# A change to a kernel

A Trainium2 kernel in raw Bass. Each change is traced through the code before it is run; then its result is given, and at the end why.

## The inputs

From the reference program:

~~~python
kernel_name = 'mk_metaformer_d1_conv_nhwc512_r4_04e763'
~~~

The reference program's inputs, by name, type and shape:

~~~text
x: float32 [4, 32, 49, 128]
L0_conv_Wq: float32 [128, 128]
L0_conv_Wk: float32 [128, 128]
L0_conv_Wv: float32 [128, 128]
L0_conv_Wp: float32 [128, 128]
L0_conv_bp: float32 [128]
L0_conv_wq: float32 []
L0_conv_wk: float32 []
L0_conv_wv: float32 []
L0_conv_wa: float32 []
L0_conv_wp: float32 []
L0_ffn_Wg: float32 [128, 8]
L0_ffn_W1: float32 [8, 128, 512]
L0_ffn_b1: float32 [8, 512]
L0_ffn_W2: float32 [8, 512, 128]
L0_ffn_b2: float32 [8, 128]
~~~

## The kernel

This version passes the check below. Parts that the changes do not touch are left out, as marked.

~~~python
from contextlib import ExitStack
import concourse.bass as bass
from concourse import mybir
ALU = mybir.AluOpType
ACT = mybir.ActivationFunctionType
AX = mybir.AxisListType
F32 = mybir.dt.float32
BF16 = mybir.dt.bfloat16
F32R = mybir.dt.float32r
I32 = mybir.dt.int32
F16 = mybir.dt.float16
class Steps:
    def __init__(self, engine, semaphore):
        self.engine, self.semaphore, self.base, self.count = engine, semaphore, 0, 0
# ... lines 15 to 20 left out
def metaformer_block(nc, x, Wq, Wk, Wv, Wp, bp, lif_w, Wg, W1, b1, W2, b2, out):
    T, B, N, C = x.shape
    TB = T * B
    E, _, HID = W1.shape
    HB = HID // 128
    HEADS = 8
    D = C // HEADS
# ... lines 28 to 30 left out
    TOK = TB * N
    TILES = TOK // 128
    R = 7
    G = TILES // R
    SB = 8
    BLOCKS = TB // SB
    BC = SB * N
    LAG = 3
# ... lines 39 to 41 left out
    W = R * 128
    GATE_CUTS = [0, 7, 15, 23, 30, 36, 39, 42, 45, TILES]
    GR = max(b - a for a, b in zip(GATE_CUTS, GATE_CUTS[1:]))
    BT = BLOCKS // T
    CHOOSE_FROM = 11
    SHARE1_AT = 10
# ... lines 48 to 50 left out
    ROWS = 256
    SENDING = 5
    HALVES = ROWS // 128
    CAP = TOK + ROWS
    PIECES = 2 * TOK // ROWS + E - 1
    PIECES += -PIECES % 4
    PAYLOAD = C + 2
    SKIPPED = 2.0 ** 20
    COUNTS = -(-TOK // ROWS)
    assert 2 * TOK % ROWS == 0
# ... lines 61 to 66 stand in the diff
    GATES = len(GATED)
    def tiles(phase, g):
        return GATED[g] if phase else (R * g, R * g + R)
# ... lines 70 to 74 left out
    def sent_until(g):
        return 16 * 2 * sum(GATED[i][1] - GATED[i][0] for i in range(g % SENDING, g, SENDING))
# ... lines 77 to 79 left out
    norm2_slot = {g: norm2_block(g) + LAG + 1 for g in range(GATES)}
    END = max(norm2_slot.values()) + 2
    share1_slot = {}
# ... lines 83 to 88 stand in the diff
        return [g for g in range(GATES) if norm2_slot[g] + behind == slot]
# ... lines 90 to 108 left out
    norm_rank = {x: i for i, x in enumerate(norm_order)}
    item_rank, ring = {}, {}
    for s in range(-1, END):
# ... lines 112 to 117 stand in the diff
            return ctx.enter_context(nc.sbuf_tensor(name, shape, dt))
# ... lines 119 to 125 stand in the diff
        spikes = [sb(f"spikes{i}", [128, 3, SB, NPAD], BF16) for i in range(2)]
        H_all = sb("H_all", [128, 3, 4, SB, N])
        H = [H_all[:, i] for i in range(3)]
# ... lines 129 to 136 left out
        VY = sb("VY", [128, BT, BC])
# ... lines 138 to 141 left out
        identf = sb("identf", [128, 128])
# ... lines 143 to 160 left out
        W2_s = sb("W2_s", [128, E, HB, C])
        b1r = sb("b1r", [E * HB, 128])
        b1c = sb("b1c", [128, E * HB])
        b2b = sb("b2b", [128, E, C])
        rank = sb("rank", [128, E])
        score = sb("score", [128, TILES, 2])
        XG = [sb(f"XG{i}", [128, GR, PAYLOAD]) for i in range(SENDING)]
        w1_high = [sb(f"w1_high{i}", [128, HID], F32R) for i in range(2)]
        w1_low = [sb(f"w1_low{i}", [128, HID], F32R) for i in range(2)]
        rows_high = [sb(f"rows_high{i}", [128, ROWS], F32R) for i in range(2)]
        rows_low = [sb(f"rows_low{i}", [128, ROWS], F32R) for i in range(2)]
        pad_rows = sb("pad_rows", [128, HALVES, PAYLOAD])
# ... lines 173 to 178 left out
        before = sb("before", [128, 128], BF16)
        all_ones = sb("all_ones", [128, 128], BF16)
        filled = sb("filled", [128, E])
        place = [sb(f"place{i}", [128, 2, GR], I32) for i in range(SENDING)]
        upto = sb("upto", [128, E, E])
        region = sb("region", [128, E])
        counts_at = sb("counts_at", [128, COUNTS])
        piece_no = sb("piece_no", [128, PIECES])
        count1 = sb("count1", [128, 5, E])
        piece_rank = sb("piece_rank", [128, PIECES])
        piece_f = sb("piece_f", [128, 2, PIECES])
        piece_expert = sb("piece_expert", [128, PIECES], I32)
        piece_start = sb("piece_start", [128, PIECES], I32)
        region_end = sb("region_end", [128, E], I32)
        rows_in = [sb(f"rows_in{i}", [128, HALVES, PAYLOAD]) for i in range(DEEP)]
# ... lines 194 to 211 stand in the diff
        by_token = nc.dram_tensor("by_token", (2 * TOK, C), F32, kind="Internal").ap()
# ... lines 213 to 215 left out
        ffn_in = sem("ffn_in")
        w1_in = sem("w1_in")
# ... lines 218 to 223 left out
        w_turned = sem("w_turned")
# ... lines 225 to 230 left out
        token_ready = sem("token_ready")
        xn_ready = sem("xn_ready")
        xt_turned = sem("xt_turned")
        ring_done = sem("ring_done")
        ring_copied = sem("ring_copied")
# ... lines 236 to 241 left out
        y_copied = sem("y_copied")
# ... lines 243 to 248 left out
        osp_ready = sem("osp_ready")
        osp_turned = sem("osp_turned")
        res_added = sem("res_added")
# ... lines 252 to 257 stand in the diff
        share1_ready = sem("share1_ready")
# ... lines 259 to 262 left out
        first_ready = sem("first_ready")
        filled_ready = sem("filled_ready")
        ranked = sem("ranked")
        place_ready = sem("place_ready")
        scattered = [sem(f"scattered{i}") for i in range(SENDING)]
        region_ready = sem("region_ready")
        pieces_ready = sem("pieces_ready")
        padded = sem("padded")
        piece_in = [sem(f"piece_in{i}") for i in range(DEEP)]
        piece_read = sem("piece_read")
        piece_turned = sem("piece_turned")
        piece_copied = sem("piece_copied")
        w1_set = sem("w1_set")
        w2_set = sem("w2_set")
        up_done = sem("up_done")
        gelu_done = sem("gelu_done")
        down_done = sem("down_done")
        rows_ready = sem("rows_ready")
        rows_taken = sem("rows_taken")
        rows_sent = [sem(f"rows_sent{i}") for i in range(DEEP)]
# ... lines 283 to 288 left out
        def _(sp):
# ... lines 290 to 302 left out
            sp.wait_ge(rows_padded, 16)
            def reshape_y(i):
                block = y_rows[i * YROWS:i * YROWS + YROWS, :]
                sp.wait_ge(y_copied, i + 1)
                with nc.allow_non_contiguous_dma(reason="a channel's tokens of one image"):
                    sp.dma_start(block[0:BC, :].rearrange("r c -> (r c)").rearrange("(b c n) -> c b n", b=SB, n=N),
                                 y_cols[i % 2][:]).then_inc(y_out[i % 2], 16)
                sp.wait_ge(y_out[i % 2], 16 * (i // 2 + 1))
# ... lines 311 to 338 stand in the diff
            for g in range(G):
                sp.dma_start(shares[g], by_token_v[:, R * g:R * g + R]).then_inc(shares_in[g], 16)
            for g in range(G):
                sp.wait_ge(out_ready, g + 1)
                sp.dma_start(out_v[:, R * g:R * g + R, :], X[:, R * g:R * g + R, :]).then_inc(stored, 16)
            sp.wait_ge(stored, 16 * G)
        @block.gpsimd
        def _(pool):
# ... lines 347 to 376 left out
            pool.memset(chosen[:], 0.0).then_inc(consts, 1)
# ... lines 378 to 398 stand in the diff
                pool.sem_inc(rows_taken, 1)
                for a in range(HALVES):
# ... lines 401 to 406 stand in the diff
            with nc.allow_non_contiguous_dma(reason="a column of biases"):
                for i, w in enumerate((Wq, Wk, Wv, Wp)):
# ... lines 409 to 419 left out
            def normalise(phase, g):
# ... lines 421 to 423 left out
                elif g >= SENDING:
                    act.wait_ge(scattered[g % SENDING], sent_until(g))
                k0, k1 = tiles(phase, g)
                for n in range(k0, k1):
                    dst = XG[g % SENDING][:, n - k0, 0:C] if phase else XN[:, n - k0, :]
                    m = nc.scalar.activation(dst, X[:, n, :], ACT.Identity, scale=ln[:, phase, 5, n:n + 1],
                                             bias=ln[:, phase, 1, n:n + 1])
                m.then_inc(xn_ready, 1)
            def copy_item(item):
# ... lines 433 to 439 stand in the diff
                                         ACT.Copy).then_inc(ring_copied, 1)
                    return
                slot = b + (LAG if w == 3 else 0)
# ... lines 443 to 469 left out
            def copy_y(i):
# ... lines 471 to 473 left out
                nc.scalar.activation(y_cols[i % 2][:].rearrange("p b n -> p (b n)"), PS[:, Y_BANK, 0:BC],
                                     ACT.Copy, scale=D ** -0.5).then_inc(y_copied, 1)
            def gate_exponents():
# ... lines 477 to 483 stand in the diff
                    act.wait_ge(w_turned, 1)
                    nc.scalar.activation(wT[:].rearrange("p a c -> p (a c)"), PS[:, 0, :],
                                         ACT.Copy).then_inc(w_ready, 1)
# ... lines 487 to 489 left out
                for it in ring[slot][0][:1]:
                    copy_item(it)
                if 1 <= slot <= BLOCKS:
# ... lines 493 to 537 stand in the diff
                for r in range(R):
                    n = R * g + r
                    m = nc.scalar.activation(shares[g][:, r, 1, :], shares[g][:, r, 1, :], ACT.Copy,
# ... lines 541 to 543 left out
        def _(v):
# ... lines 545 to 548 left out
            def chain(ins):
                steps.wait(do(ins))
# ... lines 551 to 559 left out
                    norm_mark["sum"] = do(v.tensor_tensor(l[:, 0, :], s[:, 1, :], s[:, 4, :], ALU.add))
# ... lines 561 to 703 left out
                    gate_mark["place"] = do(v.tensor_tensor(
                        t, small[:, 0:n, :], filled[:].unsqueeze(1).to_broadcast([128, n, E]), ALU.add))
# ... lines 706 to 731 left out
            def gate_stage(slot, point):
                for g in gate_group(slot, 1):
                    rank_rows(g, point)
                for g in range(G):
                    if slot == share1_slot[g] and point == SHARE1_AT:
# ... lines 737 to 742 stand in the diff
                for stage in range(6):
# ... lines 744 to 774 left out
            def split_wp():
# ... lines 776 to 778 left out
                chain(v.tensor_tensor(wres[:, 0, :], WpT, wpT[:, 0, :], ALU.subtract))
                chain(v.tensor_copy(wpT[:, 1, :], wres[:, 0, :]))
# ... lines 781 to 786 stand in the diff
            prepare_states()
            v.wait_ge(consts, NCONST)
# ... lines 789 to 794 stand in the diff
                    h, cur = H[slot % 3], slice(lo, hi)
                    last = ("qkv", 3, slot - LAG, 0) if slot >= LAG else ("qkv", 2, slot, 0)
                    v.wait_ge(ring_copied, item_rank[last] + 1)
# ... lines 798 to 830 left out
                    if slot >= LAG:
# ... lines 832 to 835 left out
                        if slot >= BLOCKS:
                            v.wait_ge(osp_ready, ob + 1)
# ... lines 838 to 843 left out
                    split_wp()
# ... lines 845 to 920 stand in the diff
                rows = X[:, R * g:R * g + R, :]
# ... lines 922 to 927 left out
                v.tensor_tensor(rows, rows, shares[g][:, :, 1, :], ALU.add).then_inc(out_ready, 1)
        @block.tensor
        def _(pe):
# ... lines 931 to 934 left out
            m.then_inc(w_turned, 1)
            pe.matmul(PS[:, GATE_BANK, 0:E], ones[:], Wg_s[:], start=True, stop=True).then_inc(wg_summed, 1)
            pe.wait_ge(w_ready, 1)
# ... lines 938 to 945 stand in the diff
                    k0, k1 = (k - first for k in turn_cuts(w, b)[c])
                    pe.wait_ge(xn_ready, norm_rank[w, b] + 1)
                    for r in range(k0, k1):
                        m = pe.transpose(bank[:, (r - k0) * 128:(r - k0) * 128 + 128], XN[:, r, :], identf[:])
                    m.then_inc(ring_done, 1)
                    if item == last_turn(w, b):
                        pe.wait_ge(ring_done, n + 1)
# ... lines 953 to 987 left out
            def query(i):
                pe.wait_ge(kv_masked, i + 1)
                if i:
                    pe.wait_ge(y_copied, i)
# ... lines 992 to 995 left out
            def turn_out(g):
# ... lines 997 to 1002 stand in the diff
# ... lines 1003 to 1006 left out
            def logits1(g):
                pe.wait_ge(wg_split, 1)
# ... lines 1009 to 1014 stand in the diff
# ... lines 1015 to 1017 left out
                m.then_inc(share1_done, 1)
# ... lines 1019 to 1031 left out
            def count_before(g):
# ... lines 1033 to 1035 left out
                for r in range(n):
# ... lines 1037 to 1042 stand in the diff
                for phase, g in norms(slot):
# ... lines 1044 to 1050 left out
                if 1 <= slot <= BLOCKS:
                    key_value(slot - 1)
# ... lines 1053 to 1105 stand in the diff
_INS = ["x", "L0_conv_Wq", "L0_conv_Wk", "L0_conv_Wv", "L0_conv_Wp", "L0_conv_bp", "lif_w", "L0_ffn_Wg",
# ... lines 1107 to 1124 left out
~~~

## The check

Each version is built for the chip and then run in the instruction-level simulator with its race detector on. The run must end, and the outputs must be finite and agree with the reference within bounds. A version can fail by a data race, a semaphore race, a deadlock, NaN or inf, wrong values, a read of memory that it has not written, or a refusal by the build. The simulator fills memory that was never written with NaN and refuses most reads of bytes that still belong to an earlier tile. The race detector takes semaphore waits and drains, with what follows from them, as order. Queue order serves between TensorE's matmuls and transposes, except in the row-tile case below; on another engine it does not order a compute instruction's write after an earlier compute instruction's read, whatever the distance. It also counts as data races, when nothing orders them, two engines on one PSUM bank and 32-partition quadrant, reads included; two matmuls from different row tiles of one tiling mode into one bank and quadrant; and two Pool instructions in which different Q7 cores both read or both write the same 16 partitions, the cores being counted from each operand's start partition. A wait on an engine's compute instruction covers its earlier compute instructions. Most reads of SBUF or PSUM bytes last written under another tensor's name are refused, padding included.

## Change 1, to the kernel above

~~~diff
--- before.py
+++ after.py
@@ -61,6 +61,20 @@
     AHEAD = 2
     DEEP = 4
     assert PIECES % DEEP == 0
+    EARLY_GATES = 4
+    EARLY = -(-(2 * 128 * GATE_CUTS[EARLY_GATES] - E * (ROWS - 1)) // ROWS)
+    B1_SLOT = 4
+    W1_FROM = 11
+    PAD_AT = 15
+    STEP_AT = {(16, 20): 0, (17, 9): 1, (17, 15): 2, (17, 21): 3, (18, 9): 4, (18, 15): 5, (18, 21): 6,
+               (19, 9): 7, (19, 15): 8, (19, 21): 9}
+    ONE_BANK = 12
+    def turn_bank(j):
+        return 7 if j >= ONE_BANK and j % 2 else 0
+    def down_bank(j):
+        return 6 if j >= ONE_BANK and j % 2 else 1
+    def steps_in(slot):
+        return [k for (at, point), k in STEP_AT.items() if at == slot]
     x_v = x.rearrange("t b n c -> (t b n) c").rearrange("(k p) c -> p k c", p=128)
     out_v = out.rearrange("t b n c -> (t b n) c").rearrange("(k p) c -> p k c", p=128)
     GATED = list(zip(GATE_CUTS[:-1], GATE_CUTS[1:]))
@@ -83,6 +97,7 @@
     for g in range(G):
         share1_slot[g] = min(s for s in range(END) if s > norm1_slot[g] and s not in share1_slot.values()
                              and s not in norm2_slot.values())
+    assert B1_SLOT not in share1_slot.values() and B1_SLOT not in norm2_slot.values()
     assert all(share1_slot[(GATED[g][1] - 1) // R] < norm2_slot[g] for g in range(GATES))
     assert all(norm2_slot[g] < norm2_slot[g + 1] for g in range(GATES - 1))
     def gate_group(slot, behind):
@@ -112,6 +127,11 @@
         ring[s] = ring_items(s)
         for it in ring[s][0] + ring[s][1]:
             item_rank[it] = len(item_rank)
+    RING, KVT_BANK, KV_BANK, Y_BANK, GATE_BANK, OUT_BANK, UP_BANK = 0, 2, 3, 5, 6, 7, 2
+    slot_items = {s: sum(len(ring[i][0] + ring[i][1]) for i in range(-1, s)) for s in range(-1, END)}
+    TAIL_ITEMS = [item_rank[it] for s in range(BLOCKS, END) for it in ring[s][0] + ring[s][1]]
+    def ring_bank(n):
+        return OUT_BANK if n in TAIL_ITEMS else RING + n % 2
     ctx = ExitStack()
     with ctx:
         def sb(name, shape, dt=F32):
@@ -119,7 +139,6 @@
         def sem(name):
             return ctx.enter_context(nc.semaphore(name))
         PS = ctx.enter_context(nc.psum_tensor("PS", [128, 8, 512], F32))
-        RING, KVT_BANK, KV_BANK, Y_BANK, GATE_BANK, OUT_BANK = 0, 2, 3, 5, 6, 7
         X = sb("X", [128, TILES, C])
         XN = sb("XN", [128, R, C])
         xT = sb("xT", [128, TOK])
@@ -194,18 +213,20 @@
         target = [sb(f"target{i}", [128, HALVES], I32) for i in range(DEEP)]
         lneps1 = sb("lneps1", [128, 1])
         lneps2 = sb("lneps2", [128, 1])
-        gelu_first = sb("gelu_first", [128, 1])
+        done256 = sb("done256", [128, E + 1])
+        early_upto = sb("early_upto", [128, E])
         hid = [sb(f"hid{i}", [128, HB, ROWS]) for i in range(2)]
         w2_now = [sb(f"w2_now{i}", [128, HB * C])[:] for i in range(2)]
         rows_out = [osp[:].bitcast(F32)[:, i * ROWS:(i + 1) * ROWS].rearrange("p (a c) -> p a c", a=HALVES)
                     for i in range(DEEP)]
-        spare = VY[:].rearrange("p n b -> p (n b)")
+        spare = xT[:, E * HID:TOK]
         passed = spare[:, 0:2 * PIECES * E].rearrange("p (k j e) -> p k j e", k=2, e=E)
         tally = spare[:, 2 * PIECES * E:2 * PIECES * E + E * COUNTS].rearrange("p (e m) -> p e m", e=E)
-        W1_s = H_all[:].rearrange("p i w s n -> p (i w s n)")[:, 0:E * HID].rearrange("p (e h) -> p e h", e=E)
+        W1_s = xT[:, 0:E * HID].rearrange("p (e h) -> p e h", e=E)
+        spare_h = H_all[:].rearrange("p i w s n -> p (i w s n)")
         y_rows = nc.dram_tensor("y_rows", (BLOCKS * YROWS, C), F16, kind="Internal").ap()
         shares = ([xT[:, i * 2 * W:(i + 1) * 2 * W] for i in range(3)]
-                  + [W1_s.rearrange("p e h -> p (e h)")[:, i * 2 * W:(i + 1) * 2 * W] for i in range(2)]
+                  + [spare_h[:, i * 2 * W:(i + 1) * 2 * W] for i in range(2)]
                   + [W2_s[:].rearrange("p e b c -> p (e b c)")[:, i * 2 * W:(i + 1) * 2 * W] for i in range(2)])
         shares = [a.rearrange("p (n k c) -> p n k c", k=2, c=C) for a in shares]
         by_expert = nc.dram_tensor("by_expert", (E * CAP + ROWS, PAYLOAD), F32, kind="Internal").ap()
@@ -252,6 +273,8 @@
         logits_done = sem("logits_done")
         gate_in = sem("gate_in")
         gate_scaled = sem("gate_scaled")
+        b1_turned = sem("b1_turned")
+        b1_copied = sem("b1_copied")
         wg_summed = sem("wg_summed")
         wg_split = sem("wg_split")
         share1_done = sem("share1_done")
@@ -311,28 +334,46 @@
                 if i >= 2:
                     sp.wait_ge(hy_used, i - 1)
                 sp.dma_start_transpose(y_turned[i % 2][:], block).then_inc(y_back[i % 2], 16)
-            for i in range(BLOCKS):
+            def load_w1(part):
+                last = (E * HID - 1) // BC
+                sp.wait_ge(ring_done, item_rank["qkv", 2, last, 0] + 1)
+                sp.wait_ge(share1_done, (E * HID - 1) // W + 1)
+                sp.dma_start(W1_s[:, 2 * part:2 * part + 2], W1[2 * part:2 * part + 2].rearrange("e c h -> c e h")
+                             ).then_inc(w1_in, 16)
+            def fetch(j):
+                start = sp.value_load(piece_start[0:1, j:j + 1], min_val=0, max_val=E * CAP)
+                sp.wait_ge(piece_read, j + 1)
+                sp.dma_start(rows_in[j % DEEP][:], by_expert[bass.ds(start, ROWS), :]
+                             .rearrange("(p a) c -> p a c", a=HALVES)).then_inc(piece_in[j % DEEP], 16)
+            def scattered_until(groups):
+                for i in range(SENDING):
+                    last = max((g for g in range(groups) if g % SENDING == i), default=None)
+                    if last is not None:
+                        sp.wait_ge(scattered[i], sent_until(last + SENDING))
+            for i in range(BLOCKS - 1):
                 reshape_y(i)
-            sp.wait_ge(osp_ready, BLOCKS)
-            sp.dma_start(W1_s, W1.rearrange("e c h -> c e h")).then_inc(w1_in, 16)
+                if 0 <= i - W1_FROM < 4:
+                    load_w1(i - W1_FROM)
+            sp.wait_ge(pieces_ready, 1)
+            scattered_until(EARLY_GATES)
+            for j in range(DEEP):
+                fetch(j)
+            reshape_y(BLOCKS - 1)
+            for j in range(DEEP, PAD_AT):
+                fetch(j)
             sp.wait_ge(region_ready, 1)
             pad_src = pad_rows[:]
             for e in range(E // 2):
                 end = sp.value_load(region_end[0:1, e:e + 1], min_val=e * CAP, max_val=e * CAP + TOK)
                 sp.dma_start(by_expert[bass.ds(end, ROWS), :].rearrange("(p a) c -> p a c", a=HALVES),
                              pad_src).then_inc(padded, 16)
-            sp.wait_ge(pieces_ready, 1)
-            first_starts = [sp.value_load(piece_start[0:1, j:j + 1], min_val=0, max_val=E * CAP) for j in range(DEEP)]
+            for j in range(PAD_AT, EARLY):
+                fetch(j)
+            sp.wait_ge(pieces_ready, 2)
             sp.wait_ge(padded, 16 * (E + 1))
-            for i in range(SENDING):
-                last = max(g for g in range(GATES) if g % SENDING == i)
-                sp.wait_ge(scattered[i], sent_until(last + SENDING))
-            for j in range(PIECES):
-                start = (first_starts[j] if j < DEEP else
-                         sp.value_load(piece_start[0:1, j:j + 1], min_val=0, max_val=E * CAP))
-                sp.wait_ge(piece_read, j + 1)
-                sp.dma_start(rows_in[j % DEEP][:], by_expert[bass.ds(start, ROWS), :]
-                             .rearrange("(p a) c -> p a c", a=HALVES)).then_inc(piece_in[j % DEEP], 16)
+            scattered_until(GATES)
+            for j in range(EARLY, PIECES):
+                fetch(j)
             for b in range(DEEP):
                 sp.wait_ge(rows_sent[b], 16 * HALVES * (PIECES // DEEP))
             sp.wait_ge(down_done, PIECES + AHEAD)
@@ -378,21 +419,9 @@
             m = steps.mark(pool.memset(pad_rows[:], 0.0))
             steps.wait(m)
             pool.memset(pad_rows[:, :, C:C + 1], SKIPPED).then_inc(consts, 1)
-            def scatter(g):
-                pool.wait_ge(place_ready, 2 * g + 2)
-                pool.wait_ge(first_ready, g + 1)
-                pool.wait_ge(token_ready, g + 1)
-                pool.wait_ge(xn_ready, norm_rank[1, g] + 1)
-                for r in range(GATED[g][1] - GATED[g][0]):
-                    for k in range(2):
-                        pool.indirect_dma_start(by_expert, bass.IndirectOffsetOnAxis(
-                            ap=place[g % SENDING][:, k, r:r + 1], axis=0), XG[g % SENDING][:, r, :], None).then_inc(scattered[g % SENDING], 16)
-            for slot in range(-1, END):
-                for g in gate_group(slot, 1):
-                    scatter(g)
             last_row = pool.alloc_register("last_row")
             pool.reg_mov(last_row, 2 * TOK - 1)
-            for j in range(PIECES):
+            def send(j):
                 b = j % DEEP
                 pool.wait_ge(piece_read, DEEP + j + 1)
                 pool.wait_ge(rows_ready, AHEAD + j + 1)
@@ -401,6 +430,25 @@
                     pool.indirect_dma_start(by_token, bass.IndirectOffsetOnAxis(
                         ap=target[b][:, a:a + 1], axis=0), rows_out[b][:, a, :], None,
                         bounds_check=last_row, oob_is_err=False).then_inc(rows_sent[b], 16)
+            def scatter(g, sent_at={}):
+                pool.wait_ge(place_ready, 2 * g + 2)
+                pool.wait_ge(first_ready, g + 1)
+                pool.wait_ge(token_ready, g + 1)
+                pool.wait_ge(xn_ready, norm_rank[1, g] + 1)
+                for r in range(GATED[g][1] - GATED[g][0]):
+                    for j, at in sent_at.items():
+                        if at == r:
+                            send(j)
+                    for k in range(2):
+                        pool.indirect_dma_start(by_expert, bass.IndirectOffsetOnAxis(
+                            ap=place[g % SENDING][:, k, r:r + 1], axis=0), XG[g % SENDING][:, r, :], None).then_inc(scattered[g % SENDING], 16)
+            for slot in range(-1, END):
+                for g in gate_group(slot, 1):
+                    steps_now = [k - 1 for k in steps_in(slot - 1)[-1:] + steps_in(slot)[:-1] if k]
+                    n = GATED[g][1] - GATED[g][0]
+                    scatter(g, {j: 1 + i * (n - 1) // len(steps_now) for i, j in enumerate(steps_now)})
+            for j in range(max(STEP_AT.values()) - 1, PIECES):
+                send(j)
         NCONST = 13
         @block.scalar
         def _(act):
@@ -433,7 +481,7 @@
                 kind, w, b, c = item
                 n = item_rank[item]
                 act.wait_ge(ring_done, n + 1)
-                bank = PS[:, RING + n % 2, :]
+                bank = PS[:, ring_bank(n), :]
                 if kind == "turn":
                     k0, k1 = turn_cuts(w, b)[c]
                     nc.scalar.activation(xT[:, 128 * k0:128 * k1], bank[:, 0:128 * (k1 - k0)],
@@ -477,7 +525,30 @@
                 act.wait_ge(gate_scaled, 2)
                 nc.scalar.activation(below[:], below[:], ACT.Exp).then_inc(gate_exp, 1)
                 nc.scalar.activation(below2[:, 1], below2[:, 0], ACT.Exp).then_inc(gate_exp, 1)
-                nc.scalar.activation(gelu_first[:], lneps1[:], ACT.Gelu)
+            def expert_on_act(j):
+                return act.value_load(piece_expert[0:1, j:j + 1], min_val=0, max_val=E - 1)
+            def gelu(j):
+                b = j % 2
+                e = expert_on_act(j)
+                act.wait_ge(down_done, j + 1)
+                for hb in range(HB):
+                    act.wait_ge(up_done, HB * (j + AHEAD) + hb + 1)
+                    nc.scalar.activation(hid[b][:, hb, :], PS[:, UP_BANK + hb, 0:ROWS], ACT.Gelu,
+                                         bias=b1c[:, bass.ds(e * HB + hb, 1)]).then_inc(gelu_done, 1)
+            def set_w2(j):
+                b = j % 2
+                if j in (0, EARLY):
+                    act.wait_ge(pieces_ready, 2 if j else 1)
+                e = expert_on_act(j)
+                act.wait_ge(down_done, j + 1)
+                nc.scalar.activation(w2_now[b],
+                                     W2_s[:].rearrange("p e b c -> p (e b c)")[:, bass.ds(e * HB * C, HB * C)],
+                                     ACT.Copy).then_inc(w2_set, 1)
+            def piece_on_act(j):
+                if j == 0:
+                    act.wait_ge(b1_copied, 1)
+                set_w2(j)
+                gelu(j)
             for slot in range(-1, END):
                 if slot < 0:
                     spread(0, 0)
@@ -493,45 +564,34 @@
                     mask_kv(slot - 1)
                 for it in ring[slot][0][1:]:
                     copy_item(it)
+                late_steps = steps_in(slot) if slot > BLOCKS else []
+                for k in late_steps[:1]:
+                    piece_on_act(k)
                 if slot >= 0:
                     for x_ in norms(slot):
                         spread(*x_)
                 if 1 <= slot <= BLOCKS:
                     copy_y(slot - 1)
+                for k in late_steps[1:2]:
+                    piece_on_act(k)
                 if slot >= 0:
                     for x_ in norms(slot):
                         normalise(*x_)
                 for it in ring[slot][1]:
                     copy_item(it)
-            act.wait_ge(region_ready, 1)
-            for e in range(E // 2, E):
-                end = act.value_load(region_end[0:1, e:e + 1], min_val=e * CAP, max_val=e * CAP + TOK)
-                act.dma_start(by_expert[bass.ds(end, ROWS), :].rearrange("(p a) c -> p a c", a=HALVES),
-                              pad_rows[:]).then_inc(padded, 16)
-            act.dma_start(by_expert[E * CAP:E * CAP + ROWS, :].rearrange("(p a) c -> p a c", a=HALVES),
-                          pad_rows[:]).then_inc(padded, 16)
+                for k in late_steps[2:] if slot > BLOCKS else steps_in(slot):
+                    piece_on_act(k)
+            for j in range(max(STEP_AT.values()) + 1, PIECES):
+                piece_on_act(j)
+                if j == PAD_AT - DEEP:
+                    act.wait_ge(region_ready, 1)
+                    for e in range(E // 2, E):
+                        end = act.value_load(region_end[0:1, e:e + 1], min_val=e * CAP, max_val=e * CAP + TOK)
+                        act.dma_start(by_expert[bass.ds(end, ROWS), :].rearrange("(p a) c -> p a c", a=HALVES),
+                                      pad_rows[:]).then_inc(padded, 16)
+                    act.dma_start(by_expert[E * CAP:E * CAP + ROWS, :].rearrange("(p a) c -> p a c", a=HALVES),
+                                  pad_rows[:]).then_inc(padded, 16)
             gate_exponents()
-            def expert_on_act(j):
-                return act.value_load(piece_expert[0:1, j:j + 1], min_val=0, max_val=E - 1)
-            def gelu(j, b):
-                e = expert_on_act(j)
-                act.wait_ge(down_done, j + 1)
-                for hb in range(HB):
-                    act.wait_ge(up_done, HB * (j + AHEAD) + hb + 1)
-                    nc.scalar.activation(hid[b][:, hb, :], PS[:, hb, 0:ROWS], ACT.Gelu,
-                                         bias=b1c[:, bass.ds(e * HB + hb, 1)]).then_inc(gelu_done, 1)
-            def set_w2(j, b):
-                e = expert_on_act(j)
-                act.wait_ge(down_done, j + 1)
-                nc.scalar.activation(w2_now[b],
-                                     W2_s[:].rearrange("p e b c -> p (e b c)")[:, bass.ds(e * HB * C, HB * C)],
-                                     ACT.Copy).then_inc(w2_set, 1)
-            act.wait_ge(pieces_ready, 1)
-            set_w2(0, 0)
-            for j in range(PIECES):
-                gelu(j, j % 2)
-                if j < PIECES - 1:
-                    set_w2(j + 1, (j + 1) % 2)
             act.wait_ge(shares_ready, 1)
             for g in range(G):
                 act.wait_ge(shares_in[g], 16)
@@ -737,6 +797,11 @@
                         first_share(g)
                 for g in gate_group(slot, 0):
                     choose(g, point - CHOOSE_FROM)
+                if (slot, point) in STEP_AT:
+                    piece_step(STEP_AT[slot, point])
+                if slot == B1_SLOT and point == SHARE1_AT:
+                    v.wait_ge(b1_turned, 1)
+                    v.tensor_copy(b1c[:], PS[:, GATE_BANK, 0:E * HB]).then_inc(b1_copied, 1)
             def first_norm():
                 v.wait_ge(x_in[0], 16)
                 row_stats(range(R))
@@ -781,6 +846,101 @@
                 chain(v.tensor_tensor(wres[:, 1, :], wres[:, 0, :], wpT[:, 1, :], ALU.subtract))
                 v.tensor_copy(wpT[:, 2, :], wres[:, 1, :]).then_inc(wp_split, 1)
                 v.wait_ge(wp_split, 1)
+            def set_up(j, b):
+                e = v.value_load(piece_expert[0:1, j:j + 1], min_val=0, max_val=E - 1)
+                w1 = W1_s.rearrange("p e h -> p (e h)")[:, bass.ds(e * HID, HID)]
+                v.wait_ge(up_done, HB * (j + 1))
+                v.tensor_copy(w1_high[b % 2][:], w1).then_inc(w1_set, 1)
+                if j >= AHEAD:
+                    rows_up(j, b)
+                v.wait_ge(w1_set, 2 * j + 1)
+                v.tensor_tensor(w1_low[b % 2][:], w1, w1_high[b % 2][:].bitcast(F32), ALU.subtract).then_inc(w1_set, 1)
+                if j >= AHEAD:
+                    rows_down(j, b)
+            def rows_up(j, b):
+                v.wait_ge(piece_turned, j + 1)
+                v.tensor_copy(rows_high[b % 2][:], PS[:, turn_bank(j), 0:ROWS]).then_inc(piece_copied, 1)
+            def rows_down(j, b):
+                v.wait_ge(piece_copied, 2 * j + 1)
+                v.tensor_tensor(rows_low[b % 2][:], PS[:, turn_bank(j), 0:ROWS], rows_high[b % 2][:].bitcast(F32),
+                                ALU.subtract).then_inc(piece_copied, 1)
+            def set_target(j, b, n):
+                v.wait_ge(piece_turned, j + 1)
+                if not (isinstance(n, int) and n == 0):
+                    v.wait_ge(rows_sent[b], 16 * HALVES * n)
+                v.scalar_tensor_tensor(target[b][:], rows_in[b][:, :, C + 1], piece_rank[:, j:j + 1],
+                                       rows_in[b][:, :, C], ALU.not_equal, ALU.add).then_inc(piece_read, 1)
+            def add_b2(j, b):
+                e = v.value_load(piece_expert[0:1, j:j + 1], min_val=0, max_val=E - 1)
+                v.wait_ge(down_done, AHEAD + j + 1)
+                b2_e = b2b[:].rearrange("p e c -> p (e c)")[:, bass.ds(e * C, C)]
+                v.tensor_tensor(rows_out[b], PS[:, down_bank(j), 0:ROWS].rearrange("p (a c) -> p a c", a=HALVES),
+                                b2_e.unsqueeze(1).to_broadcast([128, HALVES, C]), ALU.add).then_inc(rows_ready, 1)
+            def next_piece(j):
+                set_up(j + AHEAD, (j + AHEAD) % DEEP)
+                add_b2(j, j % DEEP)
+                set_target(j + AHEAD, (j + AHEAD) % DEEP, (j + AHEAD) // DEEP)
+            def piece_step(k):
+                if k == 0:
+                    v.wait_ge(w1_in, 16 * 4)
+                    for j in range(AHEAD):
+                        set_up(j, j)
+                    for j in range(AHEAD):
+                        rows_up(j, j)
+                        rows_down(j, j)
+                        set_target(j, j, 0)
+                else:
+                    next_piece(k - 1)
+            spread_to = lambda a, n: a.unsqueeze(1).to_broadcast([128, n, E])
+            def count_pieces(less):
+                chain(v.scalar_tensor_tensor(count1[:, 0], filled[:], -float(less), region[:], ALU.add, ALU.subtract))
+                chain(v.tensor_tensor(tally, counts_at[:].unsqueeze(1).to_broadcast([128, E, COUNTS]),
+                                      count1[:, 0].unsqueeze(2).to_broadcast([128, E, COUNTS]), ALU.is_lt))
+                chain(v.tensor_reduce(count1[:, 1], tally, AX.X, ALU.add))
+            def add_up(pieces_of, sums):
+                chain(v.tensor_tensor(tally[:, :, 0:E], upto[:], spread_to(pieces_of, E), ALU.mult))
+                chain(v.tensor_reduce(sums, tally[:, :, 0:E], AX.X, ALU.add))
+            def find_experts(j0, j1, sums):
+                n, cols = j1 - j0, slice(j0, j1)
+                chain(v.tensor_tensor(passed[:, 0, 0:n], piece_no[:, 0:n].unsqueeze(2).to_broadcast([128, n, E]),
+                                      spread_to(sums, n), ALU.is_ge))
+                chain(v.tensor_reduce(piece_f[:, 0, cols], passed[:, 0, 0:n], AX.X, ALU.add))
+                chain(v.tensor_scalar(piece_f[:, 0, cols], piece_f[:, 0, cols], E - 1.0, None, ALU.min))
+                do(v.tensor_scalar(piece_rank[:, cols], piece_f[:, 0, cols], -1.0, float(E), ALU.mult, ALU.add))
+                chain(v.tensor_copy(piece_expert[:, cols], piece_f[:, 0, cols]))
+            def find_starts(j0, j1, skips):
+                n, cols = j1 - j0, slice(j0, j1)
+                chain(v.tensor_tensor(passed[:, 1, 0:n], passed[:, 0, 0:n], spread_to(skips, n), ALU.mult))
+                chain(v.tensor_reduce(piece_f[:, 1, cols], passed[:, 1, 0:n], AX.X, ALU.add))
+                chain(v.scalar_tensor_tensor(piece_f[:, 1, cols], piece_no[:, 0:n], float(ROWS), piece_f[:, 1, cols],
+                                             ALU.mult, ALU.add))
+            def early_pieces():
+                count_pieces(ROWS - 1)
+                add_up(count1[:, 1], early_upto[:])
+                find_experts(0, EARLY, early_upto[:])
+                chain(v.tensor_scalar(count1[:, 3], count1[:, 1], -float(ROWS), float(CAP), ALU.mult, ALU.add))
+                find_starts(0, EARLY, count1[:, 3])
+                v.tensor_copy(piece_start[:, 0:EARLY], piece_f[:, 1, 0:EARLY]).then_inc(pieces_ready, 1)
+                v.wait_ge(pieces_ready, 1)
+            def early_rows():
+                chain(v.tensor_scalar(early_upto[:], early_upto[:], float(EARLY), float(ROWS), ALU.min, ALU.mult))
+                do(v.memset(done256[:, E:E + 1], 0.0))
+                do(v.tensor_copy(done256[:, 0:1], early_upto[:, 0:1]))
+                chain(v.tensor_tensor(done256[:, 1:E], early_upto[:, 1:E], early_upto[:, 0:E - 1], ALU.subtract))
+            def later_pieces():
+                do(v.tensor_scalar(count1[:, 2], count1[:, 1], float(ROWS), None, ALU.mult))
+                chain(v.scalar_tensor_tensor(count1[:, 4], done256[:, 0:E], -1.0 / ROWS, count1[:, 1], ALU.mult, ALU.add))
+                add_up(count1[:, 4], count1[:, 0])
+                find_experts(EARLY, PIECES, count1[:, 0])
+            def later_starts():
+                cols = slice(EARLY, PIECES)
+                chain(v.scalar_tensor_tensor(count1[:, 3], done256[:, 1:E + 1], float(CAP), count1[:, 2], ALU.add,
+                                             ALU.subtract))
+                find_starts(EARLY, PIECES, count1[:, 3])
+                chain(v.tensor_scalar(piece_f[:, 1, cols], piece_f[:, 1, cols], done256[:, 0:1], None, ALU.add))
+                v.tensor_scalar(piece_start[:, cols], piece_f[:, 1, cols], float(E * CAP), None,
+                                ALU.min).then_inc(pieces_ready, 1)
+                v.wait_ge(pieces_ready, 2)
             v.sem_inc(piece_read, DEEP)
             v.sem_inc(rows_ready, AHEAD)
             first_norm()
@@ -789,6 +949,8 @@
             chain(v.tensor_copy(filled[:], region[:]))
             split_wg()
             for slot in range(END):
+                if slot == BLOCKS:
+                    early_pieces()
                 if slot < SLOTS:
                     lo = 0 if slot < BLOCKS else 3
                     hi = 4 if slot >= LAG else 3
@@ -845,76 +1007,20 @@
             v.wait_ge(filled_ready, GATES)
             chain(v.tensor_copy(region_end[:], filled[:]))
             v.sem_inc(region_ready, 1)
-            spread_to = lambda a, n: a.unsqueeze(1).to_broadcast([128, n, E])
-            chain(v.tensor_tensor(count1[:, 0], filled[:], region[:], ALU.subtract))
-            chain(v.tensor_tensor(tally, counts_at[:].unsqueeze(1).to_broadcast([128, E, COUNTS]),
-                                  count1[:, 0].unsqueeze(2).to_broadcast([128, E, COUNTS]), ALU.is_lt))
-            chain(v.tensor_reduce(count1[:, 1], tally, AX.X, ALU.add))
-            chain(v.tensor_tensor(tally[:, :, 0:E], upto[:], spread_to(count1[:, 1], E), ALU.mult))
-            chain(v.tensor_reduce(count1[:, 2], tally[:, :, 0:E], AX.X, ALU.add))
-            chain(v.tensor_scalar(count1[:, 3], count1[:, 1], -float(ROWS), float(CAP), ALU.mult, ALU.add))
-            chain(v.tensor_tensor(passed[:, 0], piece_no[:].unsqueeze(2).to_broadcast([128, PIECES, E]),
-                                  spread_to(count1[:, 2], PIECES), ALU.is_ge))
-            chain(v.tensor_reduce(piece_f[:, 0], passed[:, 0], AX.X, ALU.add))
-            chain(v.tensor_scalar(piece_f[:, 0], piece_f[:, 0], E - 1.0, None, ALU.min))
-            chain(v.tensor_scalar(piece_rank[:], piece_f[:, 0], -1.0, float(E), ALU.mult, ALU.add))
-            chain(v.tensor_copy(piece_expert[:], piece_f[:, 0]))
-            chain(v.tensor_tensor(passed[:, 1], passed[:, 0], spread_to(count1[:, 3], PIECES), ALU.mult))
-            chain(v.tensor_reduce(piece_f[:, 1], passed[:, 1], AX.X, ALU.add))
-            chain(v.scalar_tensor_tensor(piece_f[:, 1], piece_no[:], float(ROWS), piece_f[:, 1], ALU.mult, ALU.add))
-            chain(v.tensor_scalar(piece_start[:], piece_f[:, 1], float(E * CAP), None, ALU.min))
-            v.wait_ge(ffn_in, 16 * 3)
-            v.wait_ge(w_turned, 2)
-            v.wait_ge(w1_in, 16)
-            v.tensor_copy(b1c[:], PS[:, 1, 0:E * HB]).then_inc(pieces_ready, 1)
-            v.wait_ge(pieces_ready, 1)
+            step = max(STEP_AT.values())
+            piece_step(step + 1)
+            count_pieces(0)
+            early_rows()
+            piece_step(step + 2)
+            later_pieces()
+            piece_step(step + 3)
+            later_starts()
             v.tensor_tensor(below[:], below[:], bc(ln[:, 1, 5, :]), ALU.mult).then_inc(gate_scaled, 1)
             v.tensor_tensor(below2[:, 0], below2[:, 0], ln[:, 1, 5, :], ALU.mult).then_inc(gate_scaled, 1)
-            def set_up(j, b):
-                e = v.value_load(piece_expert[0:1, j:j + 1], min_val=0, max_val=E - 1)
-                w1 = W1_s.rearrange("p e h -> p (e h)")[:, bass.ds(e * HID, HID)]
-                v.wait_ge(up_done, HB * (j + 1))
-                v.tensor_copy(w1_high[b % 2][:], w1).then_inc(w1_set, 1)
-                if j >= AHEAD:
-                    rows_up(j, b)
-                v.wait_ge(w1_set, 2 * j + 1)
-                v.tensor_tensor(w1_low[b % 2][:], w1, w1_high[b % 2][:].bitcast(F32), ALU.subtract).then_inc(w1_set, 1)
-                if j >= AHEAD:
-                    rows_down(j, b)
-            def rows_up(j, b):
-                v.wait_ge(piece_turned, j + 1)
-                v.tensor_copy(rows_high[b % 2][:], PS[:, 6 + b % 2, 0:ROWS]).then_inc(piece_copied, 1)
-            def rows_down(j, b):
-                v.wait_ge(piece_copied, 2 * j + 1)
-                v.tensor_tensor(rows_low[b % 2][:], PS[:, 6 + b % 2, 0:ROWS], rows_high[b % 2][:].bitcast(F32),
-                                ALU.subtract).then_inc(piece_copied, 1)
-            def set_target(j, b, n):
-                v.wait_ge(piece_turned, j + 1)
-                if not (isinstance(n, int) and n == 0):
-                    v.wait_ge(rows_sent[b], 16 * HALVES * n)
-                v.scalar_tensor_tensor(target[b][:], rows_in[b][:, :, C + 1], piece_rank[:, j:j + 1],
-                                       rows_in[b][:, :, C], ALU.not_equal, ALU.add).then_inc(piece_read, 1)
-            def add_b2(j, b):
-                e = v.value_load(piece_expert[0:1, j:j + 1], min_val=0, max_val=E - 1)
-                v.wait_ge(down_done, AHEAD + j + 1)
-                b2_e = b2b[:].rearrange("p e c -> p (e c)")[:, bass.ds(e * C, C)]
-                v.tensor_tensor(rows_out[b], PS[:, 4 + b % 2, 0:ROWS].rearrange("p (a c) -> p a c", a=HALVES),
-                                b2_e.unsqueeze(1).to_broadcast([128, HALVES, C]), ALU.add).then_inc(rows_ready, 1)
-            def next_piece(j, b, n):
-                b2, n2 = (b + AHEAD) % DEEP, n + (b + AHEAD) // DEEP
-                set_up(j + AHEAD, b2)
-                add_b2(j, b)
-                set_target(j + AHEAD, b2, n2)
-            for j in range(AHEAD):
-                set_up(j, j)
-            for j in range(AHEAD):
-                rows_up(j, j)
-                rows_down(j, j)
-                set_target(j, j, 0)
-            for j in range(PIECES - AHEAD):
-                next_piece(j, j % DEEP, j // DEEP)
-            for b in range(DEEP - AHEAD, DEEP):
-                add_b2(PIECES - DEEP + b, b)
+            for k in range(step + 4, PIECES - AHEAD + 1):
+                piece_step(k)
+            for j in range(PIECES - AHEAD, PIECES):
+                add_b2(j, j % DEEP)
             gate_shares()
             for g in range(G):
                 v.wait_ge(shares_in[g], 16)
@@ -938,8 +1044,11 @@
             def ring_item(item):
                 kind, w, b, c = item
                 n = item_rank[item]
-                bank = PS[:, RING + n % 2, :]
-                if n >= 2:
+                bank = PS[:, ring_bank(n), :]
+                if n in TAIL_ITEMS:
+                    pe.wait_ge(ring_copied, n)
+                    pe.wait_ge(res_added, sum(norm2_slot[i] <= b + LAG - 1 for i in range(GATES)))
+                elif n >= 2:
                     pe.wait_ge(ring_copied, n - 1)
                 if kind == "turn":
                     first = tiles(w, b)[0]
@@ -997,6 +1106,9 @@
                 pe.wait_ge(osp_ready, norm2_block(g) + 1)
                 if g:
                     pe.wait_ge(res_added, g)
+                tail = [n for n in TAIL_ITEMS if n < slot_items[norm2_slot[g]]]
+                if tail:
+                    pe.wait_ge(ring_copied, max(tail) + 1)
                 k0, k1 = GATED[g]
                 for k in range(k0, k1):
                     m = pe.transpose(PS[:, OUT_BANK, :].bitcast(BF16)[:, (k - k0) * 128:(k - k0) * 128 + 128],
@@ -1009,6 +1121,8 @@
                 pe.wait_ge(ring_copied, item_rank[last_turn(0, g)] + 1)
                 if g:
                     pe.wait_ge(share1_ready, g)
+                if share1_slot[g] > B1_SLOT:
+                    pe.wait_ge(b1_copied, 1)
                 ranked_groups = sum(norm2_slot[i] < share1_slot[g] for i in range(GATES))
                 if ranked_groups:
                     pe.wait_ge(filled_ready, ranked_groups)
@@ -1037,6 +1151,53 @@
                     m = pe.matmul(small[:, r + 1:n + 1, :], all_ones[:],
                                   chosen[:, r:r + 1, :].to_broadcast([128, n - r, E]), start=False, stop=(r == n - 1))
                 m.then_inc(ranked, 1)
+            def turn_piece(j, b, n):
+                pe.wait_ge(piece_in[b], 16 * (n + 1))
+                if j:
+                    pe.wait_ge(piece_copied, 2 * (j - 1 if j <= ONE_BANK else j - 2) + 2)
+                else:
+                    pe.wait_ge(ring_copied, min(TAIL_ITEMS))
+                if j == ONE_BANK + 1:
+                    pe.wait_ge(res_added, GATES)
+                    pe.wait_ge(ring_copied, len(item_rank))
+                for a in range(HALVES):
+                    m = pe.transpose(PS[:, turn_bank(j), a * 128:a * 128 + 128], rows_in[b][:, a, 0:C], identf[:])
+                m.then_inc(piece_turned, 1)
+            def up(j, b):
+                pe.wait_ge(piece_copied, 2 * j + 2)
+                if j:
+                    pe.wait_ge(gelu_done, HB * j)
+                else:
+                    pe.wait_ge(y_copied, BLOCKS)
+                for hb in range(HB):
+                    cols = slice(hb * 128, hb * 128 + 128)
+                    high, low = w1_high[b % 2][:, cols], w1_low[b % 2][:, cols]
+                    rows, rows_l = rows_high[b % 2][:], rows_low[b % 2][:]
+                    pe.matmul(PS[:, UP_BANK + hb, 0:ROWS], high, rows, start=True, stop=False)
+                    pe.matmul(PS[:, UP_BANK + hb, 0:ROWS], high, rows_l, start=False, stop=False)
+                    pe.matmul(PS[:, UP_BANK + hb, 0:ROWS], low, rows, start=False, stop=True).then_inc(up_done, 1)
+            def down(j, b, last=False):
+                if last:
+                    pe.wait_ge(gelu_done, HB * (j + 1))
+                pe.wait_ge(rows_ready, j + 2 if j <= ONE_BANK else j + 1)
+                if j == ONE_BANK + 1:
+                    pe.wait_ge(filled_ready, GATES)
+                for a in range(HALVES):
+                    for hb in range(HB):
+                        m = pe.matmul(PS[:, down_bank(j), a * 128:a * 128 + 128], hid[b % 2][:, hb, a * 128:a * 128 + 128],
+                                      w2_now[b % 2][:, hb * C:hb * C + C], start=(hb == 0), stop=(hb == HB - 1))
+                m.then_inc(down_done, 1)
+            def next_products(j):
+                turn_piece(j + AHEAD, (j + AHEAD) % DEEP, (j + AHEAD) // DEEP)
+                up(j + 1, (j + 1) % DEEP)
+                down(j, j % DEEP)
+            def piece_products(k):
+                if k == 0:
+                    turn_piece(0, 0, 0)
+                    turn_piece(1, 1, 0)
+                    up(0, 0)
+                else:
+                    next_products(k - 1)
             pe.sem_inc(up_done, AHEAD * HB)
             pe.sem_inc(down_done, AHEAD)
             for slot in range(-1, END):
@@ -1053,53 +1214,27 @@
                 for g in range(G):
                     if slot == share1_slot[g]:
                         logits1(g)
+                if slot == B1_SLOT:
+                    pe.wait_ge(ffn_in, 16 * 3)
+                    pe.wait_ge(share1_ready, sum(at < B1_SLOT for at in share1_slot.values()))
+                    pe.transpose(PS[:, GATE_BANK, 0:E * HB], b1r[:], identf[0:E * HB, 0:E * HB]).then_inc(b1_turned, 1)
                 for g in gate_group(slot, 0):
                     logits(g)
                 for it in ring[slot][0][first:]:
                     ring_item(it)
                 if 1 <= slot <= BLOCKS:
                     query(slot - 1)
+                late_steps = steps_in(slot)
+                for k in late_steps[:-1]:
+                    piece_products(k)
                 for it in ring[slot][1]:
                     ring_item(it)
+                for k in late_steps[-1:]:
+                    piece_products(k)
                 for g in gate_group(slot, 0):
                     count_before(g)
-            pe.wait_ge(ffn_in, 16 * 3)
-            pe.wait_ge(ring_copied, len(item_rank))
-            pe.transpose(PS[:, 1, 0:E * HB], b1r[:], identf[0:E * HB, 0:E * HB]).then_inc(w_turned, 1)
-            def turn_piece(j, b, n):
-                pe.wait_ge(piece_in[b], 16 * (n + 1))
-                for a in range(HALVES):
-                    m = pe.transpose(PS[:, 6 + b % 2, a * 128:a * 128 + 128], rows_in[b][:, a, 0:C], identf[:])
-                m.then_inc(piece_turned, 1)
-            def up(j, b):
-                pe.wait_ge(piece_copied, 2 * j + 2)
-                if j:
-                    pe.wait_ge(gelu_done, HB * j)
-                for hb in range(HB):
-                    cols = slice(hb * 128, hb * 128 + 128)
-                    high, low = w1_high[b % 2][:, cols], w1_low[b % 2][:, cols]
-                    rows, rows_l = rows_high[b % 2][:], rows_low[b % 2][:]
-                    pe.matmul(PS[:, hb, 0:ROWS], high, rows, start=True, stop=False)
-                    pe.matmul(PS[:, hb, 0:ROWS], high, rows_l, start=False, stop=False)
-                    pe.matmul(PS[:, hb, 0:ROWS], low, rows, start=False, stop=True).then_inc(up_done, 1)
-            def down(j, b, last=False):
-                if last:
-                    pe.wait_ge(gelu_done, HB * (j + 1))
-                pe.wait_ge(rows_ready, j + 1)
-                for a in range(HALVES):
-                    for hb in range(HB):
-                        m = pe.matmul(PS[:, 4 + b % 2, a * 128:a * 128 + 128], hid[b % 2][:, hb, a * 128:a * 128 + 128],
-                                      w2_now[b % 2][:, hb * C:hb * C + C], start=(hb == 0), stop=(hb == HB - 1))
-                m.then_inc(down_done, 1)
-            turn_piece(0, 0, 0)
-            turn_piece(1, 1, 0)
-            up(0, 0)
-            def next_products(j, b, n):
-                turn_piece(j + AHEAD, (b + AHEAD) % DEEP, n + (b + AHEAD) // DEEP)
-                up(j + 1, (b + 1) % DEEP)
-                down(j, b)
-            for j in range(PIECES - AHEAD):
-                next_products(j, j % DEEP, j // DEEP)
+            for k in range(max(STEP_AT.values()) + 1, PIECES - AHEAD + 1):
+                piece_products(k)
             up(PIECES - 1, DEEP - 1)
             down(PIECES - 2, DEEP - 2)
             down(PIECES - 1, DEEP - 1, last=True)
~~~

### Trace

1. The diff in order.
   - Constants: EARLY_GATES, EARLY, B1_SLOT, W1_FROM, PAD_AT, STEP_AT, `turn_bank`, `down_bank`, `steps_in`, and an assert on B1_SLOT.
   - `ring_bank` puts ring items of slots from BLOCKS on into bank 7. UP_BANK is 2.
   - `done256` and `early_upto` replace `gelu_first`. `spare` and `W1_s` move into `xT`, and two `shares` go to H_all.
   - Semaphores `b1_turned` and `b1_copied` are new.
   - SP: W1 is loaded in four parts, fetches start early, and pads are written later.
   - Pool: `send(j)` is split out, some sends run inside `scatter`, and the rest follow in a loop.
   - ACT: `set_w2` and `gelu` run inside the slots, and the pads come later.
   - Vector: `piece_step`, the b1 copy, early and later piece lists.
   - PE: b1 transpose at slot 4, waits for the tail banks, pieces inside slots.

2. Sizes. G = 7, because `shares` has 3+2+2 entries, so TILES = 49 and TOK = 6272. The W1 parts at i = 11..14 with `range(BLOCKS - 1)`, and the step slots from 16, fit BLOCKS = 16, N = 49, BC = 392. With E = 8 and HID = 512, W1_s takes xT columns 0..4095 and `spare` has 2176 columns. PIECES is 49+7 = 56, so passed and tally need 896+200 = 1096, which fits. EARLY = ceil((7680−2040)/256) = 23, and eight remainders of at most 255 guarantee 23 full pieces.

3. Gate slots. The last group needs all blocks, since `turn_out` waits `osp_ready, norm2_block(g) + 1`. So norm2_block(8) = 15 and `norm2_slot` = 15+3+1 = 19, giving END = 21. Taking each group's last token over 392, groups 3..8 give blocks 9, 11, 12, 13, 14, 15 and slots 13, 15, 16, 17, 18, 19. `early_pieces` at slot 16 therefore sees groups 0..3, tiles up to 30, as EARLY assumes.

4. Does W1 overwrite xT too early? `load_w1` waits for `ring_done` of ("qkv", 2, 10, 0) and `share1_done` 5; columns to 4095 lie in blocks 0..10 and groups 0..4. Those waits cover the readers. `spare` is written at vector slot 16, after vector's wait on the ring copies at slot 15 and the first shares. Closed as far as printed.

5. Is b1 safe in bank 6? PE waits `ffn_in` 48 and `share1_ready` for earlier slots, then transposes; vector copies at point 10 and increments `b1_copied`. Later `logits1` waits for it, and ACT waits before piece 0, which also orders W2_s after `ffn_in`. Closed.

6. Bank 7 in the tail: a ring item for block b waits `res_added` for groups with norm2_slot ≤ b+2 and the previous copy; `turn_out` waits `ring_copied` of earlier tail items. If ring[s] feeds slot s+1 (the item builder is left out), b+2 is the current slot and the wait fits.

7. Piece banks. `down(j)` for j ≤ 12 waits rows_ready j+2 = AHEAD+j, i.e. add_b2(j−1); down(14) on bank 1 waits 15, i.e. add_b2(12). turn_piece(13) on bank 7 waits all `res_added` and `ring_copied`; down(13) on bank 6 waits `filled_ready` GATES. up(0) on banks 2..5 waits `y_copied` 16. `set_w2(j)` precedes `gelu(j)` on ACT, and up(j+1) waits gelu_done 4(j+1) before down(j), so w2 is covered. Closed.

8. Slot 16 hang? SP fetches 0..3 pass on `v.sem_inc(piece_read, DEEP)`; reshape_y(15) follows and needs only y_copied 16. PE runs query(15), ring items, then turn_piece 0, 1 and up(0); vector step 0 feeds `piece_copied`. No cycle appears.

9. Pool sends, run by hand. `steps_now = [k - 1 for k in steps_in(slot - 1)[-1:] + steps_in(slot)[:-1] if k]`.
   - Slot 16: steps_in(15) is empty and [0][:-1] is empty, so none.
   - Slot 17: [0]+[1,2] gives j = 0, 1.
   - Slot 18: [3]+[4,5] gives j = 2, 3, 4.
   - Slot 19: [6]+[7,8] gives j = 5, 6, 7.
   - Slot 20: steps_in(19)[-1:] = [9] gives j = 8. Group 8 has n = 4, so at = 1 and the send is issued inside `scatter(8)`.

10. Then `for j in range(max(STEP_AT.values()) - 1, PIECES): send(j)`. The maximum is 9, so the loop starts at 8. Is slot 20 really visited? END = norm2_slot[8]+2 = 21 and `gate_group(20, 1)` returns group 8. So `send(8)` is issued twice.

11. Does any wait order the two? `send` waits `piece_read` 13 and `rows_ready` 11, both still satisfied the second time; nothing on Pool waits `rows_sent[0]`. Both copies read target[0] and rows_out[0] and write the same by_token rows. The Trainium skill's DMA page says that DMAs through the same engine are not ordered and that only the completion semaphore orders them. The two writes to the valid rows are therefore an unordered pair.

12. Further effects: rows_sent[0] gets 32 extra. Sends 0, 4, 8 make 96, and the duplicate 128. Vector's set_target(12) waits 96, which increments of the duplicate can help meet, and then overwrites target[0] while the duplicate may still read it. set_target(16) waits 128, one send short, so send(12) is uncovered. SP's final wait of 16·2·14 = 448 on rows_sent[0] can likewise be met before send(52) lands.

13. Early fetches beside later scatters: the early pieces are full rows of groups 0..3, later scatters go past `filled`, and pads start at the final `region_end`. Addresses are disjoint if judged by their run-time values.

14. Weighing. The banks, W1 move and early lists hold up on the printed lines. The duplicated send is certain on every schedule. Its first effect is two unordered DMA writes of the same by_token rows, when the second is issued; the ambiguous count on rows_sent[0], a semaphore race, comes next at set_target(12). The forecast is a data race, with the semaphore race as the alternative; values alone would hardly show it, because the duplicate normally carries equal data.

Verdict before the run: it fails with a data race (chance of passing: 10 in 100).

### Result

The version failed with a semaphore race.

~~~text
SemaphoreRace: DVE (I-8298) waits for semaphore $185 rows_sent0 >= 96, which can be met by Pool (I-1472) (incremented it to 80), Pool (I-1473) (incremented it to 96) and also by Pool (I-1495) (incremented it to 112), Pool (I-1496) (incremented it to 128): on hardware the wait may pass after either.
~~~

## Trying a fix

Steps 10 and 12 found this: I-1472 and I-1473 are send(8) inside `scatter(8)`, raising rows_sent0 to 80 and 96; I-1495 and I-1496 are the loop's repeat. set_target(12) waits 96. The repair must issue each send once, so the loop starts at 9.

~~~diff
--- before.py
+++ after.py
@@ -448,5 +448,5 @@
                     n = GATED[g][1] - GATED[g][0]
                     scatter(g, {j: 1 + i * (n - 1) // len(steps_now) for i, j in enumerate(steps_now)})
-            for j in range(max(STEP_AT.values()) - 1, PIECES):
+            for j in range(max(STEP_AT.values()), PIECES):
                 send(j)
         NCONST = 13
~~~

Sends 0 to 8 go out inside the scatters and 9 to 55 in the loop, so each buffer gets 14 sends and rows_sent ends at 448. The wait for 96 then counts sends 0, 4 and 8, and send(12) follows piece_read 17, raised after that wait. No wait or buffer is added. The remaining risk is a second fault in left-out lines, such as the reuse of osp or H_all, which the first message could have hidden. Chance of passing: 80 in 100.

The patched version passed the check.

The run confirms that the repeated send was the fault, and no second one showed; the patched version was not run on a chip. The patch cures it: each piece is sent once, with no wait added and every early send kept. Dropping piece 8 from `steps_now` at slot 20 while keeping the loop's start at 8 is another place to mend, but it would give up one early send.

## Why change 1 failed

An increment that a wait does not count is safe if it is ordered after the wait, or after the increments that the wait counted. The message applies that rule of the check; the duplicate met neither condition. Before the change one Pool loop, `for j in range(PIECES):`, sent each piece once, and the `piece_read` wait held each later send on a buffer behind Vector's wait.

A chip would be exposed too (not run). The Trainium skill's DMA page says that in-flight DMAs sharing a semaphore can fill each other's count.

The trace in hindsight. Steps 9 to 12 reached the cause, and step 12 named the exact wait. Step 14 went wrong: "Its first effect is two unordered DMA writes of the same by_token rows, when the second is issued". It assumed, without checking, that the detector would report that write pair before the wait.

The count gave firmer ground: the printed waits and increments alone show that the duplicate can fill it. How the detector treats the two indirect writes is not shown by the printed code, and the message does not show why no data race was reported first. In the failed version the write pair of step 11 is nonetheless unordered by the DMA page.

Two side remarks are also wrong, and the result does not turn on them. Step 1 says that two `shares` go to H_all, but they lay there before the change, through the old `W1_s`. Step 8 says that reshape_y(15) needs only y_copied 16, but it also waits for `y_out` and for `hy_used` 14.

The trace named no second fault: the further effects in step 12 all come from the extra send, and the patched version, which sends each piece once, has none of them.

To carry over. When a loop of DMA sends is split between an inlined part and a remainder loop, list the indices each part issues. A repeated index can make the later waits on that slot's shared semaphore ambiguous or too early, so weigh a semaphore race as well as a data race.
